# A change to a kernel

A Trainium2 kernel in raw Bass. Each change is traced through the code before it is run; then its result is given, and at the end why.

## The inputs

From the reference program:

~~~python
kernel_name = 'mk_xattn_ffn_d2_seqx_r8_b5cb1b'
~~~

The reference program's inputs, by name, type and shape:

~~~text
x: float32 [4, 512, 128]
ctx_1024: float32 [4, 77, 128]
mask_Bx1xSxS2_ik1: int32 [4, 1, 512, 77]
L0_xattn_W_q: float32 [128, 128]
L0_xattn_b_q: float32 [128]
L0_xattn_W_k: float32 [128, 128]
L0_xattn_b_k: float32 [128]
L0_xattn_W_v: float32 [128, 128]
L0_xattn_b_v: float32 [128]
L0_xattn_W_o: float32 [128, 128]
L0_xattn_b_o: float32 [128]
L0_ffn_ln1_g: float32 [128]
L0_ffn_ln1_b: float32 [128]
L0_ffn_ln2_g: float32 [128]
L0_ffn_ln2_b: float32 [128]
L0_ffn_wq: float32 [128, 128]
L0_ffn_bq: float32 [128]
L0_ffn_wk: float32 [128, 128]
L0_ffn_bk: float32 [128]
L0_ffn_wv: float32 [128, 128]
L0_ffn_bv: float32 [128]
L0_ffn_wo: float32 [128, 128]
L0_ffn_bo: float32 [128]
L0_ffn_gate_w: float32 [128, 8]
L0_ffn_gate_b: float32 [8]
L0_ffn_w1: float32 [8, 128, 512]
L0_ffn_b1: float32 [8, 512]
L0_ffn_w2: float32 [8, 512, 128]
L0_ffn_b2: float32 [8, 128]
L1_xattn_Wq: float32 [128, 128]
L1_xattn_bq: float32 [128]
L1_xattn_Wkv: float32 [128, 256]
L1_xattn_bkv: float32 [256]
L1_xattn_Wo: float32 [128, 128]
L1_xattn_bo: float32 [128]
L1_ffn_w_router: float32 [128]
L1_ffn_W1: float32 [128, 512]
L1_ffn_b1: float32 [512]
L1_ffn_W2: float32 [512, 128]
L1_ffn_b2: float32 [128]
~~~

## The kernel

This version passes the check below. Parts that the changes do not touch are left out, as marked.

~~~python
from contextlib import ExitStack
import concourse.bass as bass
from concourse import mybir
F32 = mybir.dt.float32
BF16 = mybir.dt.bfloat16
I32 = mybir.dt.int32
ALU = mybir.AluOpType
ACT = mybir.ActivationFunctionType
AX = mybir.AxisListType
B, S, D, SC = 4, 512, 128, 77
H = 16
DK = D // H
P = 128
NT = S // P
G, HG = 4, 4
W4 = HG * SC
RUNS = [(0, 103), (103, 103), (205, 103)]
RW = 103
NE, F = 8, 512
NF = F // P
TOPK = S // 2
EPS = 1e-5
CORNER = SC - 1
BIG = 2.0 ** 60
MOE_BIG = 2.0 ** 100
QSCALE = DK ** -0.5
PARTS0 = 80
SLOTS = 4
LEAD = 3
VW = DK + 1
VPAD = 32 - VW
HOT_ROWS = 104
ITEMS = NT + NE - 1
UNITS = (ITEMS + 1) // 2
W1_SLOTS = 3
W_NAMES = ["q0", "k0", "v0", "o0", "v1", "o1", "q2", "k2", "v2", "o2"]
C_NAMES = ["bq0", "bk0", "bq2", "bk2", "g1", "c1", "g2", "c2", "bv0", "bv2"]
R_NAMES = ["bo0", "bv1", "bo1", "bo2", "fb2", "router"]
TAKES = {
    "load": "S", "ctx": "TA", "ctxk": "TV", "ctxv": "TV", "mask": "VTA", "stats": "VG", "norm": "V", "residual": "G",
    "base": "G", "z": "TA", "q": "TA", "max": "TVV", "aux": "VTA", "exp": "TAA", "pv": "T", "strips": "A",
# ... lines 42 to 46 left out
BANKS = {
    "ctx": (1, "A"), "ctxk": (1, "V"), "ctxv": (2, "V"), "mask": (1, "A"), "z": (1, "A"), "q": (1, "A"),
# ... lines 49 to 53 left out
KEPT = {"pv": (2, "strips"), "pv1": (1, "strips1"), "down": (1, "ys"), "fdown": (1, "sum")}
EMPTIES = {"strips": "A", "strips1": "A", "ys": "A", "sum": "V"}
class Step:
    def __init__(self, b, kind, a=0, x=0, glued=False):
        self.b, self.kind, self.a, self.x = b, kind, a, x
        self.glued = glued
        self.p = b % 2
        self.count = {}
        self.banks = []
        self.freed = []
        self.slots = []
        self.slots_freed = []
def context_attention(add, a):
    for x in range(NT):
        add("max", a, x)
    add("aux", a)
    for x in range(3):
        add("exp", a, x)
        if x:
            add("pv", a, x - 1)
    add("pv", a, 2)
    add("strips", a)
    add("heads", a)
    add("o", a)
    add("attn", a)
# ... lines 79 to 81 left out
    def take(n, glued=False):
        nonlocal emitted
        for k in range(n):
            if emitted == units:
                return
            add("max1", 1, emitted, glued=glued or k % 2 == 1)
            emitted += 1
            for g in range(G):
                if emitted == min(per * (g + 1) + LEAD - 1, units):
                    add("rows", 1, g)
# ... lines 92 to 119 left out
def first_half(b):
    steps = []
    def add(kind, a=0, x=0, glued=False):
        steps.append(Step(b, kind, a, x, glued))
# ... lines 124 to 134 left out
    context_attention(add, 0)
# ... lines 136 to 146 left out
    steps = []
    def add(kind, a=0, x=0, glued=False):
        steps.append(Step(b, kind, a, x, glued))
# ... lines 150 to 186 left out
COST = {"max": 0.8, "exp": 1.1, "max1": 1.2, "exp1": 1.1, "up": 2.2, "down": 1.8, "stats": 3, "norm": 1.5, "z": 1.5,
# ... lines 188 to 190 left out
def merged(one, two):
    total = [sum(COST.get(s.kind, 0.5) for s in steps) for steps in (one, two)]
    at, out, todo = [0.0, 0.0], [], [list(one), list(two)]
    while todo[0] or todo[1]:
        k = 0 if todo[0] and (not todo[1] or at[0] / total[0] <= at[1] / total[1]) else 1
        while True:
            s = todo[k].pop(0)
            at[k] += COST.get(s.kind, 0.5)
            out.append(s)
            if not (todo[k] and todo[k][0].glued):
                break
    return out
def whole_order():
    order = first_half(0)
    for b in range(B):
        order += merged(second_half(b), first_half(b + 1)) if b + 1 < B else second_half(b)
    return order
ORDER = whole_order()
NAMED = {}
for _s in ORDER:
    assert (_s.b, _s.kind, _s.a, _s.x) not in NAMED, (_s.b, _s.kind, _s.a, _s.x)
    NAMED[_s.b, _s.kind, _s.a, _s.x] = _s
def number_steps():
    seen = {}
    for s in ORDER:
        for e in TAKES[s.kind]:
            seen[s.p, e] = seen.get((s.p, e), 0) + 1
            s.count[e] = seen[s.p, e]
# ... lines 219 to 223 left out
    def choose(n):
        if n == 1:
            free = [k for k in range(8) if k not in taken]
            return [min(free, key=lambda k: (when[k], k))]
        free = [k for k in range(0, 8, 2) if k not in taken and k + 1 not in taken]
        pairs = sorted(free, key=lambda k: (max(when[k], when[k + 1]), k))[:n // 2]
        return [k + j for k in pairs for j in range(2)]
    def last(ends):
        latest = {}
        for e, p, n in ends:
            latest[e, p] = max(n, latest.get((e, p), 0))
        return [(e, p, n) for (e, p), n in latest.items()]
    for i, s in enumerate(ORDER):
        if s.kind in BANKS:
# ... lines 238 to 243 left out
        elif s.kind in KEPT:
# ... lines 245 to 250 left out
        elif s.kind in EMPTIES:
# ... lines 252 to 255 left out
USES_SLOT = ("exp", "exp1", "up", "fup")
def consumer_of(s):
    if s.kind == "exp":
        return NAMED[s.b, "pv", s.a, s.x]
    if s.kind == "exp1":
        return NAMED[s.b, "pv1", 1, s.x // 2]
    return NAMED[s.b, "down" if s.kind == "up" else "fdown", 0, s.x]
def place_slots():
    for p in range(2):
        units = [s for s in ORDER if s.p == p and s.kind in USES_SLOT for _ in range(2 if s.kind == "exp" else 1)]
        for n, s in enumerate(units):
            s.slots.append(n % SLOTS)
            s.slots_freed.append(consumer_of(units[n - SLOTS]) if n >= SLOTS else None)
# ... lines 269 to 271 left out
def step(b, kind, a=0, x=0):
    return NAMED[b, kind, a, x]
def nth(e, b, kind, a=0, x=0):
    return NAMED[b, kind, a, x].count[e]
def build(nc, t):
    ctx = ExitStack()
    def sb(name, shape, dt=F32):
        return ctx.enter_context(nc.sbuf_tensor(name, shape, dt))
    def sem(name):
        return ctx.enter_context(nc.semaphore(name))
    with ctx:
        w_sb = sb("w_sb", [P, len(W_NAMES), D])
        W = {n: w_sb[:, k, :] for k, n in enumerate(W_NAMES)}
        wqk1 = sb("wqk1", [P, 2, G, P])
        c_sb = sb("c_sb", [P, len(C_NAMES)])
        C = {n: c_sb[:, k:k + 1] for k, n in enumerate(C_NAMES)}
        cq1 = sb("cq1", [P, G])
        ck1 = sb("ck1", [P, G])
        qbias = sb("qbias", [P, 2])
        qbias1 = sb("qbias1", [P, G])
        r_sb = sb("r_sb", [P, len(R_NAMES), D])
        R = {n: r_sb[:, k, :] for k, n in enumerate(R_NAMES)}
        gate_w = sb("gate_w", [P, NE])
        gate_b = sb("gate_b", [P, NE])
        w1 = sb("w1", [P, W1_SLOTS, 2, F])
        w2 = sb("w2", [P, NE, NF, D])
        fw1 = sb("fw1", [P, F])
        fb1 = sb("fb1", [P, NF])
        fw2 = sb("fw2", [P, NF, D])
        ub = sb("ub", [P, NE, F], BF16)
        b2p = sb("b2p", [P, D], BF16)
        ident = sb("ident", [P, P])
        identb = sb("identb", [P, P], BF16)
        lower = sb("lower", [P, P])
        falling = sb("falling", [P, NE])
        iota = sb("iota", [P, S])
        slot_of = sb("slot_of", [P, NT])
        before = sb("before", [P, P], BF16)
        onesb = sb("onesb", [P, P], BF16)
        tends = sb("tends", [P, NT - 1])
        inner = sb("inner", [P, NE - 1])
        items = sb("items", [P, ITEMS - 2])
        packing = sb("packing", [P, 3, ITEMS - 2])
        halfneg = sb("halfneg", [P, NT])
        cmask = sb("cmask", [P, HG])
        vmask = sb("vmask", [RW, 3, D])
        dm = sb("dm", [RW, 3, 32])
        al0 = sb("al0", [P, G, W4], BF16)
        al2 = sb("al2", [P, G, W4], BF16)
        cslope = sb("cslope", [SC, G, W4])
        corner = sb("corner", [SC, P])
        ones3 = sb("ones3", [SC, P], BF16)
        class Batch:
            def __init__(self, p):
                def own(name, shape, dt=F32):
                    return sb(f"{name}_{p}", shape, dt)
# ... lines 328 to 387 left out
        pairs = [ctx.enter_context(nc.psum_tensor(f"pair{k}", [P, 2, 512], F32)) for k in range(4)]
        def one(q, k=0):
            return pairs[q.banks[k] // 2][:, q.banks[k] % 2, :]
        def two(q, k=0):
            return pairs[q.banks[2 * k] // 2]
        pe_done, act_done, dve_done, pool_done = (
            [sem(f"{n}_done_{p}") for p in range(2)] for n in ("pe", "act", "dve", "pool"))
        done = {"T": pe_done, "A": act_done, "V": dve_done, "G": pool_done}
        x_loaded, ctx_loaded, mask_loaded, stored = (
            [sem(f"{n}_{p}") for p in range(2)] for n in ("x_loaded", "ctx_loaded", "mask_loaded", "stored"))
        w1_loaded = [sem(f"w1_loaded_{k}") for k in range(W1_SLOTS)]
        consts, consts_later, cleared, set_up, dve_set_up, b_loaded, pool_chain, pool_later, through_o, biases = (
            sem(n) for n in ("consts", "consts_later", "cleared", "set_up", "dve_set_up", "b_loaded", "pool_chain",
                             "pool_later", "through_o", "biases"))
        chain = sem("dve_chain")
        N_CONST, N_CONST_LATER = 26, 8
        ub_flat = ub[:].rearrange("p e f -> p (e f)")
        w2_flat = w2[:].rearrange("p e n d -> p (e n d)")
        def w1_count(n):
            return 16 * sum(1 if k % UNITS == UNITS - 1 and ITEMS % 2 else 2
                            for k in range(n % W1_SLOTS, n + 1, W1_SLOTS))
        def path_cells(path):
            cells = [(0, 0)]
            for i in range(1, ITEMS - 1):
                e = (path[0] >> (3 * (i - 1))) & 7 if i < 6 else (path[1] >> (3 * (i - 6))) & 7
                cells.append(((path[2] >> (2 * (i - 1))) & 3 if len(path) > 2 else None, e))
            return cells + [(NT - 1, NE - 1)]
        block = ctx.enter_context(nc.Block())
        @block.sync
        def _(sp):
            def constants():
                for dst, name in [(ident, "ident"), (c_sb, "c"), (identb, "identb"), (halfneg, "halfneg"),
                                  (w_sb, "w"), (cmask, "cmask"), (vmask, "vmask"),
                                  (al0, "al0"), (dm, "dm"), (wqk1, "wqk1"), (cq1, "cq1"), (ck1, "ck1"),
                                  (al2, "al2"), (cslope, "cslope"), (corner, "corner"), (lower, "lower"),
                                  (falling, "falling"), (iota, "iota"), (slot_of, "slot_of"),
                                  (before, "before"), (onesb, "onesb"), (tends, "tends"), (inner, "inner"),
                                  (items, "items"), (packing, "packing")]:
                    sp.dma_start(dst[:], t[name]).then_inc(consts, 16)
                sp.dma_start(r_sb[:], t["r"].partition_broadcast(P)).then_inc(consts, 16)
            def constants_of_later_steps():
                sp.wait_ge(cleared, 1)
                for k in range(1, 4):
                    sp.dma_start(b1x[32 * k:32 * k + NE], t["b1"]).then_inc(b_loaded, 16)
                    sp.dma_start(b2x[32 * k:32 * k + NE], t["b2"]).then_inc(b_loaded, 16)
                for e in range(NE):
                    sp.dma_start(ub[0:NE, e, :], t["moe_big"][:, e, :]).then_inc(b_loaded, 16)
                sp.dma_start(gate_b[:], t["gate_b"].partition_broadcast(P)).then_inc(consts_later, 16)
                for dst, name in [(gate_w, "gate_w"), (fb1, "fb1"), (fw1, "fw1"), (fw2, "fw2")]:
                    sp.dma_start(dst[:], t[name]).then_inc(consts_later, 16)
                for k in range(2):
                    sp.dma_start(w2[:, 4 * k:4 * k + 4], t["w2"][:, 4 * k:4 * k + 4]).then_inc(consts_later, 16)
                sp.dma_start(ones3[:], t["ones3"]).then_inc(consts_later, 16)
            def load(b):
                v, p = sets[b % 2], b % 2
                if b >= 2:
                    sp.wait_ge(dve_done[p], nth("V", b - 2, "norm", 3))
                    sp.wait_ge(pool_done[p], nth("G", b - 2, "base"))
                    sp.wait_ge(pe_done[p], nth("T", b - 2, "ctx"))
                    sp.wait_ge(dve_done[p], nth("V", b - 2, "mask"))
                sp.dma_start(v.xa[:], t["x"][b].rearrange("(t p) d -> p t d", p=P)).then_inc(x_loaded[p], 16)
                sp.dma_start(v.ctx_in[:], t["ctx"][b]).then_inc(ctx_loaded[p], 16)
                sp.dma_start(v.mask_in[:], t["mask"][b].rearrange("e (t p) k -> p (e t) k", p=P))\
                    .then_inc(mask_loaded[p], 16)
            load(0)
            constants()
# ... lines 454 to 485 left out
        def _(pool):
# ... lines 487 to 502 left out
            def moe_rows():
                pool.wait_ge(cleared, 1)
                pool.wait_ge(b_loaded, 16 * (6 + NE))
                links = 4
                def link(ins):
                    nonlocal links
                    links += 1
                    ins.then_inc(pool_chain, 1)
                    pool.wait_ge(pool_chain, links)
                for x, part, dst in ((b1x, bpart, None), (b2x, b2part, b2p)):
                    for k in range(3):
                        link(nc.gpsimd.tensor_copy(part[:, k], x))
                        if k < 2:
                            link(nc.gpsimd.tensor_tensor(x, x, part[:, k], ALU.subtract))
                for k in range(3):
                    rows = slice(32 * (k + 1), 32 * (k + 1) + NE)
                    link(nc.gpsimd.tensor_copy(b2p[rows], b2part[rows, k]))
                    nc.gpsimd.tensor_copy(ub[rows], bpart[rows, k].unsqueeze(1).to_broadcast([NE, NE, F]))\
                        .then_inc(pool_later, 1)
                    pool.wait_ge(pool_later, k + 1)
            for q in ORDER:
                v, b = sets[q.p], q.b
                if q.kind == "stats":
                    pool.wait_ge(consts, 16 * N_CONST)
                    pool.wait_ge(dve_done[q.p], q.count["V"])
                    nc.gpsimd.tensor_tensor(v.rstd[:], v.vareps[:], halfneg[:], ALU.pow).then_inc(pool_done[q.p], 1)
                elif q.kind == "residual":
                    if q.a == 0:
                        pool.wait_ge(biases, 1)
                        pool.wait_ge(x_loaded[q.p], 16 * (b // 2 + 1))
                        if b >= 2:
                            pool.wait_ge(dve_done[q.p], nth("V", b - 2, "attn", 2))
                    elif q.a == 1:
                        pool.wait_ge(dve_done[q.p], nth("V", b, "norm", 1))
                        pool.wait_ge(dve_done[q.p], nth("V", b, "attn", 0))
                    else:
                        pool.wait_ge(dve_done[q.p], nth("V", b, "moe"))
                        pool.wait_ge(dve_done[q.p], nth("V", b, "attn", 1))
                    x = [v.xa, v.xc, v.xb][q.a]
                    nc.gpsimd.tensor_tensor(v.res[:], x[:], R[f"bo{q.a}"].unsqueeze(1).to_broadcast([P, NT, D]),
                                            ALU.add).then_inc(pool_done[q.p], 1)
                    if b == 0 and q.a == 0:
                        moe_rows()
                elif q.kind == "base":
                    pool.wait_ge(dve_done[q.p], nth("V", b, "attn", 1))
                    nc.gpsimd.tensor_tensor(v.xb[:], v.xb[:], v.xa[:], ALU.add).then_inc(pool_done[q.p], 1)
        @block.scalar
        def _(act):
            act.wait_ge(consts, 16 * N_CONST)
            act.wait_ge(dve_set_up, 1)
            for q in ORDER:
                if "A" not in TAKES[q.kind]:
                    continue
                v, b, a, x = sets[q.p], q.b, q.a, q.x
                if "T" in TAKES[q.kind]:
                    act.wait_ge(pe_done[q.p], q.count["T"])
                if q.kind == "ctx":
                    src = one(q)
# ... lines 561 to 584 left out
                elif q.kind in ("exp1", "up", "fup"):
                    if q.slots_freed[0]:
                        act.wait_ge(pe_done[q.p], q.slots_freed[0].count["T"])
                    dst, src = v.probs[:, q.slots[0]], two(q)[:]
                    if q.kind == "up":
                        n = min(2, ITEMS - 2 * x)
                        ins = nc.scalar.activation(dst[:, 0:n], src[:, 0:n], ACT.Relu)
                    elif q.kind == "fup":
                        act.wait_ge(consts_later, 16 * N_CONST_LATER)
# ... lines 594 to 598 left out
                elif q.kind == "strips":
                    act.wait_ge(pe_done[q.p], nth("T", b, "pv", a, 2))
                    ins = nc.scalar.activation(v.strips2, two(q)[:], ACT.Copy)
                elif q.kind == "strips1":
# ... lines 603 to 613 left out
                elif q.kind == "sigmoid":
                    act.wait_ge(dve_done[q.p], nth("V", b, "score"))
                    if b >= 2:
                        act.wait_ge(dve_done[q.p], nth("V", b - 2, "sum"))
                    ins = nc.scalar.activation(v.esig[:], v.score[:], ACT.Exp, scale=-1.0)
                ins.then_inc(act_done[q.p], 1)
        @block.tensor
        def _(pe):
            pe.wait_ge(consts, 16 * N_CONST)
            pe.wait_ge(set_up, 1)
            for k in range(2):
                nc.tensor.matmul(pairs[3][:, k, 0:D], C[f"bv{2 * k}"].to_broadcast([P, P]), W[f"o{2 * k}"],
                                 start=True, stop=True).then_inc(through_o, 1)
            pe.wait_ge(biases, 1)
            def transposes(dst, src, eye, tiles=NT):
                for k in range(tiles):
                    ins = nc.tensor.transpose(dst[:, k * P:(k + 1) * P], src(k), eye)
                return ins
            def tokens(dst, x, weights, **group):
                for k in range(NT):
                    ins = nc.tensor.matmul(dst[:, k * P:(k + 1) * P], x[:, k * P:(k + 1) * P], weights,
                                           start=True, stop=True, skip_group_check=True)
                return ins
            cells = None
            for q in ORDER:
# ... lines 639 to 646 left out
                elif q.kind == "ctxk":
                    pe.wait_ge(act_done[q.p], nth("A", b, "ctx"))
# ... lines 649 to 651 left out
                elif q.kind == "ctxv":
                    pe.wait_ge(act_done[q.p], nth("A", b, "ctx"))
                    flat = v.ctxT[:].rearrange("p c k -> p (c k)")
                    for k in range(2):
# ... lines 656 to 659 left out
                elif q.kind == "mask":
                    pe.wait_ge(dve_done[q.p], q.count["V"])
                    ins = transposes(one(q)[:, 0:256].bitcast(BF16), lambda k: v.aux[0][:, k, :], identb[:])
                elif q.kind == "aux":
                    pe.wait_ge(dve_done[q.p], q.count["V"])
                    ins = transposes(one(q)[:, 0:256].bitcast(BF16), lambda k: v.aux[a][:, k, :], identb[:])
                elif q.kind == "z":
                    pe.wait_ge(dve_done[q.p], nth("V", b, "norm", [0, 2, 3, 4, 5][a]))
                    ins = transposes(one(q), lambda k: v.z[:, k, :], ident[:])
                elif q.kind == "q":
                    pe.wait_ge(act_done[q.p], step(b, "z", 0 if a == 0 else 3).count["A"])
                    ins = nc.tensor.matmul(one(q), W[f"q{a}"], v.zT[:], start=True, stop=True)
                elif q.kind in ("qp", "kp"):
# ... lines 673 to 774 left out
                elif q.kind == "logit":
                    pe.wait_ge(consts_later, 16 * N_CONST_LATER)
# ... lines 777 to 780 left out
                elif q.kind == "cum":
                    pe.wait_ge(dve_done[q.p], nth("V", b, "logit"))
                    dst = one(q)[:, 0:(NT + 1) * NE].rearrange("p (t e) -> p t e", e=NE)
                    nc.tensor.matmul(dst[:, 0:NT], before[:], v.onehot[:], start=True, stop=False, skip_group_check=True)
                    for k in range(NT):
                        nc.tensor.matmul(dst, onesb[:], v.past[:, k].unsqueeze(1).to_broadcast([P, NT + 1, NE]),
                                         start=False, stop=False, skip_group_check=True)
                    for k in range(NT - 1):
                        ins = nc.tensor.matmul(dst[:, k + 1:NT], onesb[:],
# ... lines 790 to 862 left out
        def _(dve):
            links = [0]
            def link(ins):
                links[0] += 1
                ins.then_inc(chain, 1)
                dve.wait_ge(chain, links[0])
            dve.wait_ge(consts, 16 * N_CONST)
            dve.wait_ge(set_up, 1)
            nc.vector.tensor_scalar(qbias[:, 0:1], C["bq0"], QSCALE, None, ALU.mult)
            nc.vector.tensor_scalar(qbias[:, 1:2], C["bq2"], QSCALE, None, ALU.mult)
            nc.vector.tensor_scalar(qbias1[:], cq1[:], QSCALE, None, ALU.mult).then_inc(dve_set_up, 1)
            dve.wait_ge(through_o, 2)
            nc.vector.tensor_tensor(R["bo0"], R["bo0"], pairs[3][:, 0, 0:D], ALU.add)
            nc.vector.tensor_tensor(R["bo2"], R["bo2"], pairs[3][:, 1, 0:D], ALU.add).then_inc(biases, 1)
            for q in ORDER:
# ... lines 878 to 882 left out
                if q.kind == "ctxk":
                    for k in range(2):
                        ins = nc.vector.scalar_tensor_tensor(
                            out=v.kb[2 * k][:], in0=one(q)[:, k * SC:(k + 1) * SC].unsqueeze(1).to_broadcast([P, HG, SC]),
                            scalar=C[f"bk{2 * k}"], in1=cmask[:].unsqueeze(2).to_broadcast([P, HG, SC]),
                            op0=ALU.add, op1=ALU.mult)
                elif q.kind == "ctxv":
# ... lines 890 to 893 left out
                elif q.kind == "mask":
                    dve.wait_ge(mask_loaded[q.p], 16 * (b // 2 + 1))
                    if b >= 2:
                        dve.wait_ge(pe_done[q.p], nth("T", b - 2, "aux", 0))
                    ins = nc.vector.tensor_scalar(v.aux[0][:, :, 0:SC], v.mask_in[:], 0, -BIG, ALU.is_equal, ALU.mult)
                elif q.kind == "stats":
# ... lines 900 to 991 left out
                elif q.kind == "logit":
                    dve.wait_ge(consts_later, 16 * N_CONST_LATER)
                    fall = falling[:].unsqueeze(1).to_broadcast([P, NT, NE])
# ... lines 995 to 1006 left out
                elif q.kind == "cum":
                    for k in range(NT):
                        nc.vector.tensor_tensor(
                            v.hot4[:, k, :, 0:NE], falling[:].unsqueeze(1).to_broadcast([P, 4, NE]),
# ... lines 1011 to 1014 left out
                    link(nc.vector.tensor_tensor(
                        v.over[:], src[:, NT, 1:NE].unsqueeze(2).to_broadcast([P, NE - 1, NT - 1]),
                        tends[:].unsqueeze(1).to_broadcast([P, NE - 1, NT - 1]), ALU.is_ge))
                    nc.vector.tensor_reduce(v.pos[:], v.pick[:], AX.X, ALU.add)
                    link(nc.vector.tensor_reduce(v.steps[:], v.over[:], AX.X, ALU.add))
                    link(nc.vector.tensor_tensor(v.steps[:], v.steps[:], inner[:], ALU.add))
                    link(nc.vector.tensor_tensor(
                        v.crossed[:], v.steps[:].unsqueeze(1).to_broadcast([P, n, NE - 1]),
                        items[:].unsqueeze(2).to_broadcast([P, n, NE - 1]), ALU.is_lt))
# ... lines 1024 to 1026 left out
                    link(nc.vector.tensor_tensor(v.cell[:, 1], items[:], v.cell[:, 0], ALU.subtract))
# ... lines 1028 to 1080 left out
def shape_constants():
    import numpy as np
    bf = np.dtype("bfloat16")
    def parts(a):
        out, rest = [], a.astype(np.float32)
        for _ in range(3):
            p = rest.astype(bf)
            out.append(p)
            rest = rest - p.astype(np.float32)
        return out
    slope = np.array([2.0 ** (-8.0 * (h + 1) / H) for h in range(H)], np.float32)
    keys = np.arange(SC, dtype=np.float32)
    eye = np.eye(SC, dtype=np.float32)
    al0 = np.zeros((P, G, HG, SC), np.float32)
    al0[0:SC] = eye[:, None, None, :]
    al2 = np.zeros((P, G, HG, SC), np.float32)
    linear = -slope[:, None] * (keys + (S - SC))[None, :]
    for k, p in enumerate(parts(linear)):
        al2[k] = p.astype(np.float32).reshape(G, HG, SC)
# ... lines 1100 to 1103 left out
    cslope = eye[:, None, None, :] * (-2 * slope).reshape(1, G, HG, 1)
    toks = np.arange(S - P, S, dtype=np.float32)
    head = np.arange(W4) // SC
    vmask, dm = np.zeros((RW, 3, G, HG, DK), np.float32), np.zeros((RW, 3, HG, DK), np.float32)
# ... lines 1108 to 1115 left out
    packing = np.zeros((3, n), np.float32)
    packing[0, 0:5], packing[1, 5:n], packing[2] = 8.0 ** np.arange(5), 8.0 ** np.arange(n - 5), 4.0 ** np.arange(n)
    across = lambda row: np.tile(np.asarray(row, np.float32), (P, 1))
    return {
        "iota": across(np.arange(S)),
        "slot_of": (np.arange(P)[:, None] + P * np.arange(NT)[None, :]).astype(np.float32),
        "before": (np.arange(P)[:, None] < np.arange(P)[None, :]).astype(bf),
        "onesb": np.ones((P, P), bf),
# ... lines 1124 to 1126 left out
        "packing": np.tile(packing[None], (P, 1, 1)),
        "ident": np.eye(P, dtype=np.float32),
        "identb": np.eye(P).astype(bf),
# ... lines 1130 to 1134 left out
        "falling": np.tile(np.arange(NE, 0, -1).astype(np.float32), (P, 1)),
        "halfneg": np.full((P, NT), -0.5, np.float32),
        "cmask": (np.arange(P)[:, None] // DK % HG == np.arange(HG)[None, :]).astype(np.float32),
# ... lines 1138 to 1142 left out
def kernel(**inputs):
# ... lines 1144 to 1147 left out
    x0, f0, x1, f1 = "L0_xattn_", "L0_ffn_", "L1_xattn_", "L1_ffn_"
    wkv, bkv = a[x1 + "Wkv"], a[x1 + "bkv"]
    def strips(m):
        out = np.zeros(m.shape[:-1] + (G, HG, 32), np.float32)
        out[..., 0:DK] = m.reshape(m.shape[:-1] + (G, HG, DK))
        return out.reshape(m.shape[:-1] + (G, P))
    w = [a[x0 + "W_q"].T, a[x0 + "W_k"].T, a[x0 + "W_v"].T, a[x0 + "W_o"].T,
         a[f0 + "wv"], a[f0 + "wo"],
         a[x1 + "Wq"], wkv[:, :D], wkv[:, D:], a[x1 + "Wo"]]
# ... lines 1157 to 1159 left out
    ck1 = strips(a[f0 + "bk"]).reshape(G, HG, 32)
    ck1[:, :, DK] = 1.0
    arrays = {
        "x": a["x"], "ctx": a["ctx_1024"], "mask": a["mask_Bx1xSxS2_ik1"],
        "w": np.stack(w, 1), "c": np.stack(c, 1), "r": np.stack(r, 0),
        "wqk1": np.stack([strips(a[f0 + "wq"]), strips(a[f0 + "wk"])], 1),
        "cq1": strips(a[f0 + "bq"]).T, "ck1": ck1.reshape(G, P).T,
# ... lines 1167 to 1171 left out
        "fw1": a[f1 + "W1"], "fb1": a[f1 + "b1"].reshape(NF, P).T,
        "fw2": a[f1 + "W2"].reshape(NF, P, D).transpose(1, 0, 2),
    }
    arrays.update(shape_constants())
    arrays = {k: np.ascontiguousarray(v) for k, v in arrays.items()}
    nc = bacc.Bacc("TRN2", target_bir_lowering=False, num_devices=1)
    tensors = {k: nc.dram_tensor(f"in_{k}", v.shape, mybir.dt.from_np(v.dtype), kind="ExternalInput").ap()
               for k, v in arrays.items()}
    tensors["out"] = nc.dram_tensor("out_dram", (B, S, D), F32, kind="ExternalOutput").ap()
# ... lines 1181 to 1184 left out
~~~

## The check

Each version is built for the chip and then run in the instruction-level simulator with its race detector on. The run must end, and the outputs must be finite and agree with the reference within bounds. A version can fail by a data race, a semaphore race, a deadlock, NaN or inf, wrong values, a read of memory that it has not written, or a refusal by the build. The simulator fills memory that was never written with NaN and refuses most reads of bytes that still belong to an earlier tile.

## Change 1, to the kernel above

~~~diff
--- before.py
+++ after.py
@@ -33,19 +33,22 @@
 ITEMS = NT + NE - 1
 UNITS = (ITEMS + 1) // 2
 W1_SLOTS = 3
-W_NAMES = ["q0", "k0", "v0", "o0", "v1", "o1", "q2", "k2", "v2", "o2"]
+W_NAMES = ["q0", "k0", "k2", "v0", "v2", "o0", "v1", "o1", "q2", "o2"]
+N_FIRST = 5
 C_NAMES = ["bq0", "bk0", "bq2", "bk2", "g1", "c1", "g2", "c2", "bv0", "bv2"]
+SMALL = [("c", len(C_NAMES)), ("cq1", G), ("ck1", G), ("fb1", NF), ("halfneg", NT), ("cmask", HG), ("falling", NE),
+         ("slot_of", NT), ("tends", NT - 1), ("inner", NE - 1), ("items", NT + NE - 3), ("packing", 3 * (NT + NE - 3))]
 R_NAMES = ["bo0", "bv1", "bo1", "bo2", "fb2", "router"]
 TAKES = {
     "load": "S", "ctx": "TA", "ctxk": "TV", "ctxv": "TV", "mask": "VTA", "stats": "VG", "norm": "V", "residual": "G",
-    "base": "G", "z": "TA", "q": "TA", "max": "TVV", "aux": "VTA", "exp": "TAA", "pv": "T", "strips": "A",
+    "base": "G", "bias": "TV", "z": "TA", "q": "TA", "max": "TVV", "aux": "VTA", "exp": "TAA", "pv": "T", "strips": "A",
     "heads": "TV", "o": "TA", "attn": "TV", "qp": "TA", "kp": "TA", "v": "TV", "max1": "TV", "rows": "TV",
     "exp1": "TA", "pv1": "T", "strips1": "A", "heads1": "TV", "logit": "TV", "cum": "TV", "place": "TVV", "sort": "TA", "hots": "TA",
     "up": "TA", "down": "T", "ys": "A",
     "moe": "TV", "score": "V", "rank": "TV", "fup": "TA", "sigmoid": "A", "fdown": "T", "sum": "V", "out": "VS",
 }
 BANKS = {
-    "ctx": (1, "A"), "ctxk": (1, "V"), "ctxv": (2, "V"), "mask": (1, "A"), "z": (1, "A"), "q": (1, "A"),
+    "ctx": (1, "A"), "bias": (1, "V"), "ctxk": (1, "V"), "ctxv": (2, "V"), "mask": (1, "A"), "z": (1, "A"), "q": (1, "A"),
     "max": (4, "V"), "aux": (1, "A"), "exp": (4, "A"), "heads": (2, "V"), "o": (1, "A"), "attn": (1, "V"),
     "qp": (1, "A"), "kp": (1, "A"), "v": (1, "V"), "max1": (2, "V"), "rows": (1, "V"), "exp1": (2, "A"),
     "heads1": (1, "V"), "logit": (1, "V"), "cum": (1, "V"), "place": (1, "V"),
@@ -132,6 +135,8 @@
     add("z", 0)
     add("q", 0)
     add("ctxv")
+    if b == 0:
+        add("bias")
     context_attention(add, 0)
     add("stats", 1)
     add("norm", 1)
@@ -283,10 +288,15 @@
         w_sb = sb("w_sb", [P, len(W_NAMES), D])
         W = {n: w_sb[:, k, :] for k, n in enumerate(W_NAMES)}
         wqk1 = sb("wqk1", [P, 2, G, P])
-        c_sb = sb("c_sb", [P, len(C_NAMES)])
-        C = {n: c_sb[:, k:k + 1] for k, n in enumerate(C_NAMES)}
-        cq1 = sb("cq1", [P, G])
-        ck1 = sb("ck1", [P, G])
+        small = sb("small", [P, sum(w for _, w in SMALL)])
+        Z, at = {}, 0
+        for name, width in SMALL:
+            Z[name] = small[:, at:at + width]
+            at += width
+        C = {n: Z["c"][:, k:k + 1] for k, n in enumerate(C_NAMES)}
+        cq1, ck1, fb1, halfneg, cmask = (Z[n] for n in ("cq1", "ck1", "fb1", "halfneg", "cmask"))
+        falling, slot_of, tends, inner, items = (Z[n] for n in ("falling", "slot_of", "tends", "inner", "items"))
+        packing = Z["packing"].rearrange("p (r n) -> p r n", r=3)
         qbias = sb("qbias", [P, 2])
         qbias1 = sb("qbias1", [P, G])
         r_sb = sb("r_sb", [P, len(R_NAMES), D])
@@ -296,24 +306,14 @@
         w1 = sb("w1", [P, W1_SLOTS, 2, F])
         w2 = sb("w2", [P, NE, NF, D])
         fw1 = sb("fw1", [P, F])
-        fb1 = sb("fb1", [P, NF])
         fw2 = sb("fw2", [P, NF, D])
         ub = sb("ub", [P, NE, F], BF16)
         b2p = sb("b2p", [P, D], BF16)
         ident = sb("ident", [P, P])
-        identb = sb("identb", [P, P], BF16)
+        squares = sb("squares", [P, 3, P], BF16)
+        identb, before, onesb = (squares[:, k, :] for k in range(3))
         lower = sb("lower", [P, P])
-        falling = sb("falling", [P, NE])
         iota = sb("iota", [P, S])
-        slot_of = sb("slot_of", [P, NT])
-        before = sb("before", [P, P], BF16)
-        onesb = sb("onesb", [P, P], BF16)
-        tends = sb("tends", [P, NT - 1])
-        inner = sb("inner", [P, NE - 1])
-        items = sb("items", [P, ITEMS - 2])
-        packing = sb("packing", [P, 3, ITEMS - 2])
-        halfneg = sb("halfneg", [P, NT])
-        cmask = sb("cmask", [P, HG])
         vmask = sb("vmask", [RW, 3, D])
         dm = sb("dm", [RW, 3, 32])
         al0 = sb("al0", [P, G, W4], BF16)
@@ -396,11 +396,11 @@
         x_loaded, ctx_loaded, mask_loaded, stored = (
             [sem(f"{n}_{p}") for p in range(2)] for n in ("x_loaded", "ctx_loaded", "mask_loaded", "stored"))
         w1_loaded = [sem(f"w1_loaded_{k}") for k in range(W1_SLOTS)]
-        consts, consts_later, cleared, set_up, dve_set_up, b_loaded, pool_chain, pool_later, through_o, biases = (
-            sem(n) for n in ("consts", "consts_later", "cleared", "set_up", "dve_set_up", "b_loaded", "pool_chain",
-                             "pool_later", "through_o", "biases"))
+        consts, consts_ctx, consts_self, consts_later, cleared, set_up, dve_set_up, b_loaded, pool_chain, pool_later = (
+            sem(n) for n in ("consts", "consts_ctx", "consts_self", "consts_later", "cleared", "set_up", "dve_set_up", "b_loaded", "pool_chain",
+                             "pool_later"))
         chain = sem("dve_chain")
-        N_CONST, N_CONST_LATER = 26, 8
+        N_CONST, N_CTX, N_SELF, N_LATER = 3, 4, 3, 12
         ub_flat = ub[:].rearrange("p e f -> p (e f)")
         w2_flat = w2[:].rearrange("p e n d -> p (e n d)")
         def w1_count(n):
@@ -415,29 +415,19 @@
         block = ctx.enter_context(nc.Block())
         @block.sync
         def _(sp):
-            def constants():
-                for dst, name in [(ident, "ident"), (c_sb, "c"), (identb, "identb"), (halfneg, "halfneg"),
-                                  (w_sb, "w"), (cmask, "cmask"), (vmask, "vmask"),
-                                  (al0, "al0"), (dm, "dm"), (wqk1, "wqk1"), (cq1, "cq1"), (ck1, "ck1"),
-                                  (al2, "al2"), (cslope, "cslope"), (corner, "corner"), (lower, "lower"),
-                                  (falling, "falling"), (iota, "iota"), (slot_of, "slot_of"),
-                                  (before, "before"), (onesb, "onesb"), (tends, "tends"), (inner, "inner"),
-                                  (items, "items"), (packing, "packing")]:
-                    sp.dma_start(dst[:], t[name]).then_inc(consts, 16)
-                sp.dma_start(r_sb[:], t["r"].partition_broadcast(P)).then_inc(consts, 16)
             def constants_of_later_steps():
                 sp.wait_ge(cleared, 1)
+                for dst, name in [(gate_w, "gate_w"), (iota, "iota"), (fw1, "fw1"), (fw2, "fw2"), (al2, "al2"),
+                                  (cslope, "cslope"), (corner, "corner"), (lower, "lower"), (ones3, "ones3")]:
+                    sp.dma_start(dst[:], t[name]).then_inc(consts_later, 16)
+                sp.dma_start(gate_b[:], t["gate_b"].partition_broadcast(P)).then_inc(consts_later, 16)
                 for k in range(1, 4):
                     sp.dma_start(b1x[32 * k:32 * k + NE], t["b1"]).then_inc(b_loaded, 16)
                     sp.dma_start(b2x[32 * k:32 * k + NE], t["b2"]).then_inc(b_loaded, 16)
                 for e in range(NE):
                     sp.dma_start(ub[0:NE, e, :], t["moe_big"][:, e, :]).then_inc(b_loaded, 16)
-                sp.dma_start(gate_b[:], t["gate_b"].partition_broadcast(P)).then_inc(consts_later, 16)
-                for dst, name in [(gate_w, "gate_w"), (fb1, "fb1"), (fw1, "fw1"), (fw2, "fw2")]:
-                    sp.dma_start(dst[:], t[name]).then_inc(consts_later, 16)
                 for k in range(2):
                     sp.dma_start(w2[:, 4 * k:4 * k + 4], t["w2"][:, 4 * k:4 * k + 4]).then_inc(consts_later, 16)
-                sp.dma_start(ones3[:], t["ones3"]).then_inc(consts_later, 16)
             def load(b):
                 v, p = sets[b % 2], b % 2
                 if b >= 2:
@@ -450,7 +440,10 @@
                 sp.dma_start(v.mask_in[:], t["mask"][b].rearrange("e (t p) k -> p (e t) k", p=P))\
                     .then_inc(mask_loaded[p], 16)
             load(0)
-            constants()
+            sp.dma_start(ident[:], t["ident"]).then_inc(consts, 16)
+            sp.dma_start(vmask[:], t["vmask"]).then_inc(consts_ctx, 16)
+            sp.dma_start(dm[:], t["dm"]).then_inc(consts_ctx, 16)
+            sp.dma_start(r_sb[:], t["r"].partition_broadcast(P)).then_inc(consts_self, 16)
             load(1)
             constants_of_later_steps()
             for q in ORDER:
@@ -525,29 +518,27 @@
                 if q.kind == "stats":
                     pool.wait_ge(consts, 16 * N_CONST)
                     pool.wait_ge(dve_done[q.p], q.count["V"])
-                    nc.gpsimd.tensor_tensor(v.rstd[:], v.vareps[:], halfneg[:], ALU.pow).then_inc(pool_done[q.p], 1)
+                    nc.gpsimd.tensor_tensor(v.rstd[:], v.vareps[:], halfneg, ALU.pow).then_inc(pool_done[q.p], 1)
                 elif q.kind == "residual":
-                    if q.a == 0:
-                        pool.wait_ge(biases, 1)
-                        pool.wait_ge(x_loaded[q.p], 16 * (b // 2 + 1))
-                        if b >= 2:
-                            pool.wait_ge(dve_done[q.p], nth("V", b - 2, "attn", 2))
-                    elif q.a == 1:
-                        pool.wait_ge(dve_done[q.p], nth("V", b, "norm", 1))
-                        pool.wait_ge(dve_done[q.p], nth("V", b, "attn", 0))
-                    else:
-                        pool.wait_ge(dve_done[q.p], nth("V", b, "moe"))
-                        pool.wait_ge(dve_done[q.p], nth("V", b, "attn", 1))
+                    pool.wait_ge(dve_done[q.p], nth("V", b, "norm", 2 * q.a))
+                    if q.a == 0 and b == 0:
+                        pool.wait_ge(dve_done[q.p], nth("V", b, "bias"))
                     x = [v.xa, v.xc, v.xb][q.a]
                     nc.gpsimd.tensor_tensor(v.res[:], x[:], R[f"bo{q.a}"].unsqueeze(1).to_broadcast([P, NT, D]),
                                             ALU.add).then_inc(pool_done[q.p], 1)
-                    if b == 0 and q.a == 0:
+                    if b == 0 and q.a == 1:
                         moe_rows()
                 elif q.kind == "base":
-                    pool.wait_ge(dve_done[q.p], nth("V", b, "attn", 1))
+                    pool.wait_ge(dve_done[q.p], nth("V", b, "norm", 3))
                     nc.gpsimd.tensor_tensor(v.xb[:], v.xb[:], v.xa[:], ALU.add).then_inc(pool_done[q.p], 1)
         @block.scalar
         def _(act):
+            act.dma_start(small[:], t["small"]).then_inc(consts, 16)
+            act.dma_start(squares[:], t["squares"]).then_inc(consts, 16)
+            act.dma_start(w_sb[:, 0:N_FIRST], t["w"][:, 0:N_FIRST]).then_inc(consts_ctx, 16)
+            act.dma_start(al0[:], t["al0"]).then_inc(consts_ctx, 16)
+            act.dma_start(w_sb[:, N_FIRST:], t["w"][:, N_FIRST:]).then_inc(consts_self, 16)
+            act.dma_start(wqk1[:], t["wqk1"]).then_inc(consts_self, 16)
             act.wait_ge(consts, 16 * N_CONST)
             act.wait_ge(dve_set_up, 1)
             for q in ORDER:
@@ -590,7 +581,7 @@
                         n = min(2, ITEMS - 2 * x)
                         ins = nc.scalar.activation(dst[:, 0:n], src[:, 0:n], ACT.Relu)
                     elif q.kind == "fup":
-                        act.wait_ge(consts_later, 16 * N_CONST_LATER)
+                        act.wait_ge(consts_later, 16 * N_LATER)
                         for k in range(2):
                             f = 2 * x + k
                             ins = nc.scalar.activation(dst[:, k], src[:, k], ACT.Gelu_apprx_tanh, bias=fb1[:, f:f + 1])
@@ -621,10 +612,6 @@
         def _(pe):
             pe.wait_ge(consts, 16 * N_CONST)
             pe.wait_ge(set_up, 1)
-            for k in range(2):
-                nc.tensor.matmul(pairs[3][:, k, 0:D], C[f"bv{2 * k}"].to_broadcast([P, P]), W[f"o{2 * k}"],
-                                 start=True, stop=True).then_inc(through_o, 1)
-            pe.wait_ge(biases, 1)
             def transposes(dst, src, eye, tiles=NT):
                 for k in range(tiles):
                     ins = nc.tensor.transpose(dst[:, k * P:(k + 1) * P], src(k), eye)
@@ -644,7 +631,14 @@
                 if q.kind == "ctx":
                     pe.wait_ge(ctx_loaded[q.p], 16 * (b // 2 + 1))
                     ins = nc.tensor.transpose(one(q)[:, 0:SC], v.ctx_in[:], ident[0:SC, 0:SC])
+                elif q.kind == "bias":
+                    pe.wait_ge(consts_self, 16 * N_SELF)
+                    for k in range(2):
+                        ins = nc.tensor.matmul(one(q)[:, k * D:(k + 1) * D], C[f"bv{2 * k}"].to_broadcast([P, P]),
+                                               W[f"o{2 * k}"], start=True, stop=True, skip_group_check=True)
                 elif q.kind == "ctxk":
+                    if b == 0:
+                        pe.wait_ge(consts_ctx, 16 * N_CTX)
                     pe.wait_ge(act_done[q.p], nth("A", b, "ctx"))
                     for k in range(2):
                         ins = nc.tensor.matmul(one(q)[:, k * SC:(k + 1) * SC], W[f"k{2 * k}"], v.ctxT[:, 0, :],
@@ -659,10 +653,10 @@
                                                    start=True, stop=True, skip_group_check=True)
                 elif q.kind == "mask":
                     pe.wait_ge(dve_done[q.p], q.count["V"])
-                    ins = transposes(one(q)[:, 0:256].bitcast(BF16), lambda k: v.aux[0][:, k, :], identb[:])
+                    ins = transposes(one(q)[:, 0:256].bitcast(BF16), lambda k: v.aux[0][:, k, :], identb)
                 elif q.kind == "aux":
                     pe.wait_ge(dve_done[q.p], q.count["V"])
-                    ins = transposes(one(q)[:, 0:256].bitcast(BF16), lambda k: v.aux[a][:, k, :], identb[:])
+                    ins = transposes(one(q)[:, 0:256].bitcast(BF16), lambda k: v.aux[a][:, k, :], identb)
                 elif q.kind == "z":
                     pe.wait_ge(dve_done[q.p], nth("V", b, "norm", [0, 2, 3, 4, 5][a]))
                     ins = transposes(one(q), lambda k: v.z[:, k, :], ident[:])
@@ -773,7 +767,7 @@
                     pe.wait_ge(act_done[q.p], nth("A", b, "strips1", 1, x))
                     ins = transposes(one(q), lambda k: v.strips1[:, k * P:(k + 1) * P], ident[:])
                 elif q.kind == "logit":
-                    pe.wait_ge(consts_later, 16 * N_CONST_LATER)
+                    pe.wait_ge(consts_later, 16 * N_LATER)
                     pe.wait_ge(act_done[q.p], nth("A", b, "z", 2))
                     for k in range(NT):
                         ins = nc.tensor.matmul(one(q)[:, k * NE:(k + 1) * NE], v.zT[:, k * P:(k + 1) * P], gate_w[:],
@@ -781,12 +775,12 @@
                 elif q.kind == "cum":
                     pe.wait_ge(dve_done[q.p], nth("V", b, "logit"))
                     dst = one(q)[:, 0:(NT + 1) * NE].rearrange("p (t e) -> p t e", e=NE)
-                    nc.tensor.matmul(dst[:, 0:NT], before[:], v.onehot[:], start=True, stop=False, skip_group_check=True)
-                    for k in range(NT):
-                        nc.tensor.matmul(dst, onesb[:], v.past[:, k].unsqueeze(1).to_broadcast([P, NT + 1, NE]),
+                    nc.tensor.matmul(dst[:, 0:NT], before, v.onehot[:], start=True, stop=False, skip_group_check=True)
+                    for k in range(NT):
+                        nc.tensor.matmul(dst, onesb, v.past[:, k].unsqueeze(1).to_broadcast([P, NT + 1, NE]),
                                          start=False, stop=False, skip_group_check=True)
                     for k in range(NT - 1):
-                        ins = nc.tensor.matmul(dst[:, k + 1:NT], onesb[:],
+                        ins = nc.tensor.matmul(dst[:, k + 1:NT], onesb,
                                                v.onehot[:, k].unsqueeze(1).to_broadcast([P, NT - 1 - k, NE]),
                                                start=False, stop=True, skip_group_check=True)
                 elif q.kind == "place":
@@ -870,10 +864,7 @@
             dve.wait_ge(set_up, 1)
             nc.vector.tensor_scalar(qbias[:, 0:1], C["bq0"], QSCALE, None, ALU.mult)
             nc.vector.tensor_scalar(qbias[:, 1:2], C["bq2"], QSCALE, None, ALU.mult)
-            nc.vector.tensor_scalar(qbias1[:], cq1[:], QSCALE, None, ALU.mult).then_inc(dve_set_up, 1)
-            dve.wait_ge(through_o, 2)
-            nc.vector.tensor_tensor(R["bo0"], R["bo0"], pairs[3][:, 0, 0:D], ALU.add)
-            nc.vector.tensor_tensor(R["bo2"], R["bo2"], pairs[3][:, 1, 0:D], ALU.add).then_inc(biases, 1)
+            nc.vector.tensor_scalar(qbias1[:], cq1, QSCALE, None, ALU.mult).then_inc(dve_set_up, 1)
             for q in ORDER:
                 if "V" not in TAKES[q.kind]:
                     continue
@@ -884,8 +875,12 @@
                     for k in range(2):
                         ins = nc.vector.scalar_tensor_tensor(
                             out=v.kb[2 * k][:], in0=one(q)[:, k * SC:(k + 1) * SC].unsqueeze(1).to_broadcast([P, HG, SC]),
-                            scalar=C[f"bk{2 * k}"], in1=cmask[:].unsqueeze(2).to_broadcast([P, HG, SC]),
+                            scalar=C[f"bk{2 * k}"], in1=cmask.unsqueeze(2).to_broadcast([P, HG, SC]),
                             op0=ALU.add, op1=ALU.mult)
+                elif q.kind == "bias":
+                    for k in range(2):
+                        ins = nc.vector.tensor_tensor(R[f"bo{2 * k}"], R[f"bo{2 * k}"], one(q)[:, k * D:(k + 1) * D],
+                                                      ALU.add)
                 elif q.kind == "ctxv":
                     for k in range(2):
                         ins = nc.vector.tensor_tensor(
@@ -990,8 +985,8 @@
                     ins = nc.vector.tensor_reduce(heads[:, 2 * cp:2 * cp + 2, DK:DK + 1], two(q)[:], AX.X, ALU.max,
                                                   negate=True)
                 elif q.kind == "logit":
-                    dve.wait_ge(consts_later, 16 * N_CONST_LATER)
-                    fall = falling[:].unsqueeze(1).to_broadcast([P, NT, NE])
+                    dve.wait_ge(consts_later, 16 * N_LATER)
+                    fall = falling.unsqueeze(1).to_broadcast([P, NT, NE])
                     link(nc.vector.tensor_tensor(v.logit[:], one(q)[:, 0:NT * NE].rearrange("p (t e) -> p t e", e=NE),
                                                  gate_b[:].unsqueeze(1).to_broadcast([P, NT, NE]), ALU.add))
                     link(nc.vector.tensor_reduce(v.top[:], v.logit[:], AX.X, ALU.max))
@@ -1007,24 +1002,24 @@
                 elif q.kind == "cum":
                     for k in range(NT):
                         nc.vector.tensor_tensor(
-                            v.hot4[:, k, :, 0:NE], falling[:].unsqueeze(1).to_broadcast([P, 4, NE]),
+                            v.hot4[:, k, :, 0:NE], falling.unsqueeze(1).to_broadcast([P, 4, NE]),
                             v.top[:, k:k + 1].unsqueeze(2).to_broadcast([P, 4, NE]), ALU.is_equal)
                     src = one(q)[:, 0:(NT + 1) * NE].rearrange("p (t e) -> p t e", e=NE)
                     n = ITEMS - 2
                     nc.vector.tensor_tensor(v.pick[:], src[:, 0:NT], v.onehot[:], ALU.mult)
                     link(nc.vector.tensor_tensor(
                         v.over[:], src[:, NT, 1:NE].unsqueeze(2).to_broadcast([P, NE - 1, NT - 1]),
-                        tends[:].unsqueeze(1).to_broadcast([P, NE - 1, NT - 1]), ALU.is_ge))
+                        tends.unsqueeze(1).to_broadcast([P, NE - 1, NT - 1]), ALU.is_ge))
                     nc.vector.tensor_reduce(v.pos[:], v.pick[:], AX.X, ALU.add)
                     link(nc.vector.tensor_reduce(v.steps[:], v.over[:], AX.X, ALU.add))
-                    link(nc.vector.tensor_tensor(v.steps[:], v.steps[:], inner[:], ALU.add))
+                    link(nc.vector.tensor_tensor(v.steps[:], v.steps[:], inner, ALU.add))
                     link(nc.vector.tensor_tensor(
                         v.crossed[:], v.steps[:].unsqueeze(1).to_broadcast([P, n, NE - 1]),
-                        items[:].unsqueeze(2).to_broadcast([P, n, NE - 1]), ALU.is_lt))
+                        items.unsqueeze(2).to_broadcast([P, n, NE - 1]), ALU.is_lt))
                     link(nc.vector.tensor_reduce(v.cell[:, 0], v.crossed[:], AX.X, ALU.add))
                     nc.vector.tensor_tensor(v.packs[:, 0:2], v.cell[:, 0:1].to_broadcast([P, 2, n]), packing[:, 0:2],
                                             ALU.mult)
-                    link(nc.vector.tensor_tensor(v.cell[:, 1], items[:], v.cell[:, 0], ALU.subtract))
+                    link(nc.vector.tensor_tensor(v.cell[:, 1], items, v.cell[:, 0], ALU.subtract))
                     link(nc.vector.tensor_tensor(v.packs[:, 2], v.cell[:, 1], packing[:, 2], ALU.mult))
                     link(nc.vector.tensor_reduce(v.packed[:], v.packs[:], AX.X, ALU.add))
                     ins = nc.vector.tensor_copy(v.path[:], v.packed[:])
@@ -1116,25 +1111,26 @@
     packing = np.zeros((3, n), np.float32)
     packing[0, 0:5], packing[1, 5:n], packing[2] = 8.0 ** np.arange(5), 8.0 ** np.arange(n - 5), 4.0 ** np.arange(n)
     across = lambda row: np.tile(np.asarray(row, np.float32), (P, 1))
-    return {
-        "iota": across(np.arange(S)),
+    small = {
+        "halfneg": np.full((P, NT), -0.5, np.float32),
+        "cmask": (np.arange(P)[:, None] // DK % HG == np.arange(HG)[None, :]).astype(np.float32),
+        "falling": across(np.arange(NE, 0, -1)),
         "slot_of": (np.arange(P)[:, None] + P * np.arange(NT)[None, :]).astype(np.float32),
-        "before": (np.arange(P)[:, None] < np.arange(P)[None, :]).astype(bf),
-        "onesb": np.ones((P, P), bf),
         "tends": across(P * np.arange(1, NT)),
         "inner": across(np.arange(NE - 1)),
         "items": across(np.arange(1, ITEMS - 1)),
-        "packing": np.tile(packing[None], (P, 1, 1)),
+        "packing": across(packing.reshape(-1)),
+    }
+    squares = [np.eye(P), np.arange(P)[:, None] < np.arange(P)[None, :], np.ones((P, P))]
+    return small, {
+        "iota": across(np.arange(S)),
+        "squares": np.stack(squares, 1).astype(bf),
         "ident": np.eye(P, dtype=np.float32),
-        "identb": np.eye(P).astype(bf),
         "al0": al0.reshape(P, G, W4).astype(bf),
         "al2": al2.reshape(P, G, W4).astype(bf),
         "cslope": cslope.reshape(SC, G, W4).astype(np.float32),
         "corner": np.maximum(0, toks[None, :] - keys[:, None] - (S - SC)).astype(np.float32),
         "lower": (np.arange(P)[None, :] < np.arange(P)[:, None]).astype(np.float32),
-        "falling": np.tile(np.arange(NE, 0, -1).astype(np.float32), (P, 1)),
-        "halfneg": np.full((P, NT), -0.5, np.float32),
-        "cmask": (np.arange(P)[:, None] // DK % HG == np.arange(HG)[None, :]).astype(np.float32),
         "vmask": vmask.reshape(RW, 3, D),
         "dm": dm.reshape(RW, 3, 32),
         "moe_big": big.astype(bf),
@@ -1151,28 +1147,28 @@
         out = np.zeros(m.shape[:-1] + (G, HG, 32), np.float32)
         out[..., 0:DK] = m.reshape(m.shape[:-1] + (G, HG, DK))
         return out.reshape(m.shape[:-1] + (G, P))
-    w = [a[x0 + "W_q"].T, a[x0 + "W_k"].T, a[x0 + "W_v"].T, a[x0 + "W_o"].T,
-         a[f0 + "wv"], a[f0 + "wo"],
-         a[x1 + "Wq"], wkv[:, :D], wkv[:, D:], a[x1 + "Wo"]]
+    w = [a[x0 + "W_q"].T, a[x0 + "W_k"].T, wkv[:, :D], a[x0 + "W_v"].T, wkv[:, D:], a[x0 + "W_o"].T,
+         a[f0 + "wv"], a[f0 + "wo"], a[x1 + "Wq"], a[x1 + "Wo"]]
     c = [a[x0 + "b_q"], a[x0 + "b_k"], a[x1 + "bq"], bkv[:D],
          a[f0 + "ln1_g"], a[f0 + "ln1_b"], a[f0 + "ln2_g"], a[f0 + "ln2_b"], a[x0 + "b_v"], bkv[D:]]
     r = [a[x0 + "b_o"], a[f0 + "bv"], a[f0 + "bo"], a[x1 + "bo"], a[f1 + "b2"], a[f1 + "w_router"]]
     ck1 = strips(a[f0 + "bk"]).reshape(G, HG, 32)
     ck1[:, :, DK] = 1.0
-    arrays = {
+    small, arrays = shape_constants()
+    small.update({"c": np.stack(c, 1), "cq1": strips(a[f0 + "bq"]).T, "ck1": ck1.reshape(G, P).T,
+                  "fb1": a[f1 + "b1"].reshape(NF, P).T})
+    arrays.update({
         "x": a["x"], "ctx": a["ctx_1024"], "mask": a["mask_Bx1xSxS2_ik1"],
-        "w": np.stack(w, 1), "c": np.stack(c, 1), "r": np.stack(r, 0),
+        "w": np.stack(w, 1), "small": np.concatenate([small[n] for n, _ in SMALL], 1), "r": np.stack(r, 0),
         "wqk1": np.stack([strips(a[f0 + "wq"]), strips(a[f0 + "wk"])], 1),
-        "cq1": strips(a[f0 + "bq"]).T, "ck1": ck1.reshape(G, P).T,
         "gate_w": a[f0 + "gate_w"], "gate_b": a[f0 + "gate_b"],
         "w1": a[f0 + "w1"],
         "b1": a[f0 + "b1"],
         "w2": a[f0 + "w2"].reshape(NE, NF, P, D).transpose(2, 0, 1, 3),
         "b2": a[f0 + "b2"],
-        "fw1": a[f1 + "W1"], "fb1": a[f1 + "b1"].reshape(NF, P).T,
+        "fw1": a[f1 + "W1"],
         "fw2": a[f1 + "W2"].reshape(NF, P, D).transpose(1, 0, 2),
-    }
-    arrays.update(shape_constants())
+    })
     arrays = {k: np.ascontiguousarray(v) for k, v in arrays.items()}
     nc = bacc.Bacc("TRN2", target_bir_lowering=False, num_devices=1)
     tensors = {k: nc.dram_tensor(f"in_{k}", v.shape, mybir.dt.from_np(v.dtype), kind="ExternalInput").ap()
~~~

### Trace

1. The diff, in order.
- `W_NAMES` reordered, `N_FIRST = 5`, `SMALL` column table; `TAKES`/`BANKS` gain `bias` (PE then DVE, one bank).
- `first_half`: `bias` after `ctxv` when b is 0.
- Buffers: twelve small constants become slices of `small`; `identb`, `before`, `onesb` become slices of `squares`.
- Semaphores: `consts_ctx`, `consts_self` added; `through_o`, `biases` dropped; counts 3, 4, 3, 12.
- SP: `constants()` removed, three DMAs direct plus `r_sb`; `al2`, `cslope`, `corner`, `lower`, `iota` move to `consts_later`.
- Pool: `residual` and `base` wait on norms; `moe_rows` runs after residual 1.
- ACT: six DMAs at its head.
- PE, DVE: the bias prologue becomes a step; `[:]` is dropped on slices.
- Host: `small`, `squares` and weight order.

2. Increment counts. `consts`: `ident` (SP), `small`, `squares` (ACT), so 3 x 16 = 48. `consts_ctx`: `vmask`, `dm`, first weights, `al0`, so 64. `consts_self`: `r_sb`, remaining weights, `wqk1`, so 48. `consts_later`: nine in the list, `gate_b`, two halves of `w2`, so 12 x 16 = 192. `fb1` left that group and the five moved constants entered it. Every wait asks for the full total, so a partial sum from two queues cannot satisfy it. The Trainium skill's DMA page says only the full count means landed data; these waits obey that. The tuple has ten names and ten strings.

3. Weight order. Device indices are q0, k0, k2, v0, v2, o0, v1, o1, q2, o2. Host list: W_q, W_k, `wkv[:, :D]`, W_v, `wkv[:, D:]`, W_o, wv, wo, Wq, Wo. All ten match. The two DMAs cover 0..4 and 5..9, disjoint.

4. Does any PE step read first-group weights before `pe.wait_ge(consts_ctx, 64)`? The wait is in `ctxk` at b = 0. Part of `first_half` is left out. The hunk gives z, q, ctxv, bias, then attention, so `ctxk`, absent there and needed by the scores, has its place in the unprinted earlier lines. With it ahead of `q`, the read of `W["q0"]` is covered. `vmask` is a DVE operand for `ctxv` data, and a DVE step that waits on the later PE count inherits the PE wait. `al0` belongs to attention after that.

5. Second group. PE `bias` waits `consts_self` 48 before `W["o0"]` and `W["o2"]`. DVE `bias` takes "TV", so the generic consumer wait on PE precedes its read of `R["bo0"]`, and `r_sb` has landed by then. `wqk1`, v1, o1, q2, o2 come after context attention on PE. Pool residual 0 at b = 0 waits DVE `bias`, which covers `bo0`, `bo1` and `bo2` for later Pool reads in queue order.

6. The `bias` bank. D is 128; outputs are columns 0..127 and 128..255 of one 512-column bank. Both matmuls use `start=True`. Could the second start spoil the first? The PSUM page says the start clears flag bits over the bank, not data, and nothing accumulates afterward, so both results survive. The bank has an entry `(1, "V")`; `place_banks` is partly left out but is driven by that entry. DVE reads one PSUM tensor and one SBUF tensor per instruction, which is legal. The old direct use of `pairs[3]` is gone on both sides.

7. Small constants. Widths: 10+4+4+4+4+4+8+4+3+7+9+27 = 88 columns, 352 bytes. The host concatenates in `SMALL` order; all twelve names exist, eight from `shape_constants` and four from `small.update`. `packing` is flattened row-major and viewed "p (r n)" with r = 3, n = 9: same elements. `squares` stacked on axis 1 is [128, 3, 128]: identity, p < q, ones, matching `identb`, `before`, `onesb`. Their dtype is bf16. Space shrinks or stays close: the pieces merge.

8. Constants moved to `consts_later`. `lower`, `iota`, `al2`, `cslope`, `corner` serve later stages; PE and DVE both wait 192 at `logit`. `al2` and its companion `ones3` are third-attention operands; `ones3` was already in `consts_later`. Their reading lines are left out, so no early use can be shown. The SP wait `cleared` precedes these DMAs as before.

9. Pool waits removed. Residual 0 formerly waited `x_loaded` and `attn 2` of b-2. Now it waits norm 0 of b. DVE processes norm 0 after statistics of the same x, and `first_half(b)` stands after all of `second_half(b - 2)` in `whole_order`, so the count for norm 0 at parity p exceeds that of `attn 2` of b-2: `v.res` is free. For residual 1, norm 2 follows norm 1 and attn 0. Residual 2 waits norm 4, which `z` a=3 uses for the second attention layer, after `moe`. `base` waits norm 3, beyond attn 1, and so is stricter.

10. Can those waits deadlock? Each norm needs `rstd` from Pool's `stats`. If residual 1 stood before stats 2 in ORDER, Pool would block on norm 2 while norm 2 needed Pool. Likewise `base` against stats 3, and residual 2 against stats 4. The placement lines of `first_half` and `second_half` are left out; no printed line puts a residual before its norm. If each stands after its norm, every wait points to an earlier step and one linear order admits no cycle. For b = 0, residual 0 also waits `bias`; Pool owes nothing between except that residual if stats 0 is earlier. This stays the open risk.

11. `moe_rows` after residual 1, b = 0. It waits `cleared` and 16 x 14 on `b_loaded`: 6 + 8 DMAs, issued before SP's step loop. The chain starts at `links = 4`, unchanged. Residual 1 precedes the MoE steps that use `ub` and `b2p`, so delaying production holds those readers rather than inverting an order.

12. ACT head: six HWDGE DMAs into untouched buffers, then `consts` 48. None waits, so ACT cannot stall `small` behind `dve_set_up`. DVE waits `consts` before reading `cq1` and `C`.

13. Weighing. Counts, columns, weight order and the bias chain close on printed lines. The riskiest new access is the DVE/Pool use of `r_sb`, closed by PE's `consts_self` wait and Pool's wait on `bias`. The only remaining doubt is a Pool deadlock through unprinted placement of the residuals. The forecast is a pass.

Verdict before the run: it passes the check (chance of passing: 80 in 100).

### Result

The version passed the check.

## Why change 1 passed

A near version failed with a data race:

~~~text
RaceCondition: Single-core race (core 0)
READ(w_sb) without proper synchronization with prior op WRITE(w_sb) that updates consts_self to 16, but this READ only waited on consts_self >= 0. The prior op is SDMA packets on HWDGE queue of Activation (qActDynamicHW) engines 0,1,2,3,4,5,6,7,8,9,10,11,12,13,14,15 (#4 on engine 0).
Prior Instruction I-701 : ACT DMACopy out=[dt.float32@w_sb_set+512:[[1280, 128], [1, 768]]] in=[dt.float32@in_w_set+512:[[1280, 128], [1, 768]]] queue=qActDynamicHW mode=Copy oob_is_err=True cce_op=AluOpType.bypass single_packet=False ant_dge_precooked=True  update:S[consts_self]+=16
[cut]
~~~

From that version to this one:

~~~diff
--- before.py
+++ after.py
@@ -34,6 +34,6 @@
 UNITS = (ITEMS + 1) // 2
 W1_SLOTS = 3
-W_NAMES = ["q0", "k0", "v0", "o0", "v1", "o1", "q2", "k2", "v2", "o2"]
-N_FIRST = 4
+W_NAMES = ["q0", "k0", "k2", "v0", "v2", "o0", "v1", "o1", "q2", "o2"]
+N_FIRST = 5
 C_NAMES = ["bq0", "bk0", "bq2", "bk2", "g1", "c1", "g2", "c2", "bv0", "bv2"]
 SMALL = [("c", len(C_NAMES)), ("cq1", G), ("ck1", G), ("fb1", NF), ("halfneg", NT), ("cmask", HG), ("falling", NE),
@@ -1148,7 +1148,6 @@
         out[..., 0:DK] = m.reshape(m.shape[:-1] + (G, HG, DK))
         return out.reshape(m.shape[:-1] + (G, P))
-    w = [a[x0 + "W_q"].T, a[x0 + "W_k"].T, a[x0 + "W_v"].T, a[x0 + "W_o"].T,
-         a[f0 + "wv"], a[f0 + "wo"],
-         a[x1 + "Wq"], wkv[:, :D], wkv[:, D:], a[x1 + "Wo"]]
+    w = [a[x0 + "W_q"].T, a[x0 + "W_k"].T, wkv[:, :D], a[x0 + "W_v"].T, wkv[:, D:], a[x0 + "W_o"].T,
+         a[f0 + "wv"], a[f0 + "wo"], a[x1 + "Wq"], a[x1 + "Wo"]]
     c = [a[x0 + "b_q"], a[x0 + "b_k"], a[x1 + "bq"], bkv[:D],
          a[f0 + "ln1_g"], a[f0 + "ln1_b"], a[f0 + "ln2_g"], a[f0 + "ln2_b"], a[x0 + "b_v"], bkv[D:]]
~~~

The place most easily broken is the split of `w_sb` over two semaphores. At b = 0 `ctxk` waits, of the two semaphores that cover `w_sb`, only on `consts_ctx`, in `pe.wait_ge(consts_ctx, 16 * N_CTX)`, and then reads `W["k0"]` and `W["k2"]`. PE reaches `pe.wait_ge(consts_self, 16 * N_SELF)` in `bias`, after `ctxv`. So k2, and likely v2 in `ctxv`, must be in the first DMA, `w_sb[:, 0:N_FIRST]`.

`W_NAMES` now puts q0, k0, k2, v0, v2 at indices 0 to 4, and `N_FIRST = 5` sends exactly these under `consts_ctx`. The host list `w` has the same order.

In the near version, k2 and v2 stood at indices 7 and 8 with `N_FIRST = 4`. The message names the write at `w_sb_set+512`, 768 elements wide: 512 is 4 x 128 and 768 is 6 x 128, the second weight DMA, I-701. A read had waited on `consts_self >= 0`. The reader is cut; likely it is `ctxk` reading `W["k2"]`.

The rule comes from the message and the DMA skill page: here a reader must wait, itself or through an engine that has waited, for the full increment of the DMA that wrote its bytes. The semaphore of DMAs issued earlier, as those of `consts_ctx` on ACT's queue were, gives no order. In the starting kernel PE's wait for all 26 `consts` transfers covered all of `w_sb`.

On a chip. No chip run of this version is shown, and a pass in the simulator leaves that open.

The trace in hindsight. The forecast was right. Steps 3 to 5 together decided it: both groups listed, the five of the second read after `consts_self`. But step 4 names only `W["q0"]`; the early reads of k2 and v2 from the first group are never stated.

Step 8 is false at "precedes these DMAs as before": `iota`, `lower`, `al2`, `cslope` and `corner` were issued in `constants()`, without a `cleared` wait. Step 13 is false at "The only remaining doubt": steps 4 and 8 also left placement open. Its "close on printed lines" goes too far for the bias chain: DVE's generic wait on PE and part of the bank placement are left out.

Steps 4, 8, 9, 10 and 11 rest on left-out placement of `ctxk`, norms, residuals and MoE readers. The pass settles those doubts for the simulator: no deadlock from the Pool waits and no early read of the moved constants was found.

To carry over. When one load of a packed buffer is split across DMAs with separate semaphores, list which slices are read between the two waits and check that each lies in the first DMA's index range, with the host packing in the same order.
